# A change to a kernel

A Trainium2 kernel in raw Bass. Each change is traced through the code before it is run; then its result is given, and at the end why.

## The inputs

From the reference program:

~~~python
kernel_name = 'mk_seq_postln_d2_jaxref_r8_24f7cb'
~~~

The reference program's inputs, by name, type and shape:

~~~text
L0_attn_x: float32 [4, 1024, 128]
L0_attn_Wqkv: float32 [384, 128]
L0_attn_bqkv: float32 [384]
L0_attn_Wproj: float32 [128, 128]
L0_attn_bproj: float32 [128]
L0_ffn_router_w: float32 [128, 14]
L0_ffn_rms_w: float32 [14, 128]
L0_ffn_w1: float32 [14, 128, 256]
L0_ffn_w2: float32 [14, 256, 128]
L0_ffn_rms_w_s: float32 [2, 128]
L0_ffn_w1_s: float32 [2, 128, 256]
L0_ffn_w2_s: float32 [2, 256, 128]
L1_attn_w_qkv: float32 [128, 384]
L1_attn_b_qkv: float32 [384]
L1_attn_a_q: float32 [8, 16]
L1_attn_b_q: float32 [16, 8]
L1_attn_a_v: float32 [8, 16]
L1_attn_b_v: float32 [16, 8]
L1_attn_w_proj: float32 [128, 128]
L1_attn_b_proj: float32 [128]
L1_ffn_w_gate: float32 [352, 128]
L1_ffn_w_up: float32 [352, 128]
L1_ffn_w_down: float32 [128, 352]
~~~

## The kernel

This version passes the check below. Parts that the changes do not touch are left out, as marked.

~~~python
from contextlib import ExitStack
import concourse.bass as bass
from concourse import mybir
F32 = mybir.dt.float32
BF16 = mybir.dt.bfloat16
F16 = mybir.dt.float16
I32 = mybir.dt.int32
ALU = mybir.AluOpType
ACT = mybir.ActivationFunctionType
AX = mybir.AxisListType
P = 128
ROWS, SEQ, C = 4, 1024, 128
TILES = ROWS * SEQ // P
JT = SEQ // P
H, HD = 16, 8
SCALE = HD ** -0.5
LN_EPS = 1e-5
CHUNK = 512
CHUNKS = ROWS * SEQ // CHUNK
# ... lines 20 to 22 left out
        self.eng, self.sem, self.base, self.k = eng, sem, 0, 0
# ... lines 24 to 29 left out
class Scope:
    def __init__(self, nc, ctx, tag):
        self.nc, self.ctx, self.tag = nc, ctx, tag
    def sb(self, name, shape, dtype=F32):
        return self.ctx.enter_context(self.nc.sbuf_tensor(f"{self.tag}_{name}", shape, dtype))
    def ps(self, name, shape, dtype=F32):
        return self.ctx.enter_context(self.nc.psum_tensor(f"{self.tag}_{name}", shape, dtype))
    def sem(self, name):
        return self.ctx.enter_context(self.nc.semaphore(f"{self.tag}_{name}"))
    def block(self):
        return self.ctx.enter_context(self.nc.Block())
def wait_count(eng, sem, count):
    if not (isinstance(count, int) and count <= 0):
        eng.wait_ge(sem, count)
def layer_norm_scale(dve, chain, stats, mean, rstd, tmp):
    half = P // 2
# ... lines 46 to 50 left out
    chain(dve.scalar_tensor_tensor(out=tmp[:, :], in0=tmp[:, :], scalar=0.25, in1=tmp[:, :], op0=ALU.mult,
                                   op1=ALU.mult))
    chain(dve.scalar_tensor_tensor(out=rstd[:, :], in0=rstd[:, :], scalar=1.0 / (2 * half), in1=tmp[:, :],
                                   op0=ALU.mult, op1=ALU.add))
# ... lines 55 to 65 left out
        ident = s.sb("ident", [P, P])
# ... lines 67 to 69 left out
        scores = s.sb("scores", [P, ROWS, ROWS, H])
        probs = s.sb("probs", [P, ROWS, ROWS, H])
        peak = s.sb("peak", [P, ROWS, H])
# ... lines 73 to 85 left out
        cleared = s.sem("cleared")
# ... lines 87 to 172 left out
            def exponent(j):
                sc.wait_ge(scores_ready, j + 1)
                wait_count(sc, pv_ready, j)
                sc.activation(probs[:, :, :, :], scores[:, :, :, :], ACT.Exp, scale=SCALE).then_inc(exp_ready, 1)
# ... lines 177 to 200 left out
            def weigh_values(j):
                pool.wait_ge(probs_ready, j + 1)
                wait_count(pool, heads_ready, j)
                for n in range(ROWS):
                    p_n = probs[:, n, :, :].rearrange("p m h -> p (m h)").unsqueeze(2).to_broadcast([P, ROWS * H, HD])
                    v = qkv[:, j, :, 2 * C:3 * C].rearrange("p m (h d) -> p m h d", d=HD)
                    o = pool.tensor_tensor(pv[:, n, :, :].rearrange("p m (h d) -> p (m h) d", d=HD),
                                           p_n, v, ALU.mult)
                o.then_inc(pv_ready, 1)
# ... lines 210 to 324 left out
EXPERTS = ROUTED + SHARED
HT = HIDDEN // P
# ... lines 327 to 332 left out
        self.peak = s.sb("peak", [P, 2, EXPERTS])
# ... lines 334 to 363 left out
        ident = s.sb("ident", [P, P])
# ... lines 365 to 370 left out
        minus = s.sb("minus", [P, EXPERTS])
        top = s.sb("top", [2 * EXPERTS, 1])
# ... lines 373 to 507 left out
        self.prob, self.left, self.hit, self.place, self.chosen = [
            s.sb(name, [P, TILES, ROUTED]) for name in ("prob", "left", "hit", "place", "chosen")]
        self.peak, self.first, self.total = [s.sb(name, [P, TILES]) for name in ("peak", "first", "total")]
def choose_experts(dve, chain, r, rms, logits, index, gates, down_inverse, shifted, exp_ready):
    prob, left, hit, place, chosen, peak, first, total = (
        r.prob, r.left, r.hit, r.place, r.chosen, r.peak, r.first, r.total)
# ... lines 514 to 525 left out
        chain(dve.scalar_tensor_tensor(out=place[:, :, :], in0=rank, scalar=-16.0, in1=hit[:, :, :],
                                       op0=ALU.add, op1=ALU.mult))
# ... lines 528 to 543 left out
INNER = 352
FB = 16
IB = INNER // FB
IT = 3
# ... lines 548 to 552 left out
    chain(dve.tensor_reduce(scale, values, AX.X, ALU.max, apply_absolute_value=True))
# ... lines 554 to 567 left out
def load_ffn_weights(sp, a, w_all, w_in):
    for i, name in enumerate(("w_gate", "w_up")):
        for t in range(IT):
            at = (i * IT + t) * P
# ... lines 572 to 585 left out
def stage_experts(nc, a, act, moe, w_all):
    with ExitStack() as ctx:
# ... lines 588 to 594 left out
        unit = s.sb("unit", [P, 2])
# ... lines 596 to 617 left out
        unit_set = s.sem("unit_set")
# ... lines 619 to 664 left out
        def _(pe):
            def up(e, slot, c):
# ... lines 667 to 670 left out
                at = slice(c * CHUNK, (c + 1) * CHUNK)
                for k in range(HT):
# ... lines 673 to 676 left out
                    mm = pe.matmul(out, w1_lo[:, slot, cols], moe.h_hi[:, at], start=False, stop=True)
                mm.then_inc(up_done, 1)
            def down(e, slot, c):
# ... lines 680 to 682 left out
                for t in range(TPC):
                    out = down_ps[c % 2][:, t, :]
                    cols = slice(t * P, (t + 1) * P)
                    for k in range(HT):
                        first, last = k == 0, k == HT - 1
                        pe.matmul(out, hidden_hi[:, c % 4, k, cols], w2_hi[:, slot, k, :], start=first, stop=False)
                        pe.matmul(out, hidden_hi[:, c % 4, k, cols], w2_lo[:, slot, k, :], start=False, stop=False)
                        mm = pe.matmul(out, hidden_lo[:, c % 4, k, cols], w2_hi[:, slot, k, :],
                                       start=False, stop=last)
                mm.then_inc(down_done, 1)
            def two_experts(ee, last=False):
                for slot in range(2):
                    e = 2 * ee + slot
                    for c in range(CHUNKS):
                        more, c2 = divmod(c + 2, CHUNKS)
# ... lines 698 to 707 left out
        def _(sc):
# ... lines 709 to 725 left out
            sc.activation(choice.prob[:, :, :], choice.prob[:, :, :], ACT.Exp).then_inc(exp_ready, 1)
# ... lines 727 to 733 left out
        def _(dve):
            chain = Chain(dve, dve_step)
            def keep_low(e, c):
                dve.wait_ge(hi_ready, CHUNKS * e + c + 1)
                dve.scalar_tensor_tensor(out=hidden_lo[:, c % 4, :, :].rearrange("p k x -> p (k x)"),
# ... lines 739 to 741 left out
                                         op0=ALU.mult, op1=ALU.subtract).then_inc(lo_ready, 1)
            def add(e, c):
# ... lines 744 to 746 left out
                for t in range(TPC):
                    tile = TPC * c + t
                    last = dve.scalar_tensor_tensor(
                        out=act[:, tile, :], in0=down_ps[c % 2][:, t, :], scalar=gates[:, tile, bass.ds(e, 1)],
                        in1=act[:, tile, :], op0=ALU.mult, op1=ALU.add)
                last.then_inc(added, 1)
# ... lines 753 to 767 left out
            one_expert(0, first=True)
# ... lines 769 to 772 left out
            with dve.Fori(1 + PIECES, EXPERTS - 1) as e:
# ... lines 774 to 780 left out
            add_last(CHUNKS - 1)
            vector_norm(dve, chain, act, stats, mean, rstd, shift, tmp, norm)
TERMS = 3
PAIRS = ROWS * H // 2
# ... lines 785 to 805 stand in the diff
        s = Scope(nc, ctx, "hd")
        ident = s.sb("ident", [P, P])
        mask = s.sb("mask", [P, P])
        w_k = s.sb("w_k", [P, C])
# ... lines 810 to 816 left out
        w_q = s.sb("w_q", [P, C])
        w_v = s.sb("w_v", [P, C])
        b_q = s.sb("b_q", [P, 1])
        b_v = s.sb("b_v", [1, C])
# ... lines 821 to 827 stand in the diff
        loaded = s.sem("loaded")
        lora_done = s.sem("lora_done")
        mix_ready = s.sem("mix_ready")
        folded = s.sem("folded")
# ... lines 832 to 838 left out
        high_ready = s.sem("high_ready")
        terms_ready = s.sem("terms_ready")
        cleared = s.sem("cleared")
        keys_set = s.sem("keys_set")
# ... lines 843 to 846 left out
        def _(sp):
            sp.dma_start(lora_a[:, :, :], a["lora_a"]).then_inc(loaded, 16)
            sp.dma_start(lora_b[:, :, :], a["lora_b"]).then_inc(loaded, 16)
            sp.dma_start(ident[:, :], a["ident"]).then_inc(loaded, 16)
            sp.dma_start(mask[:, :], a["head_mask"]).then_inc(loaded, 16)
            sp.dma_start(w_t[:, :, :], a["l1_w_qv_t"]).then_inc(loaded, 16)
            sp.dma_start(bias_qk[:, :], a["l1_b_qk"]).then_inc(loaded, 16)
            sp.dma_start(bias_v[:, :], a["l1_b_v"]).then_inc(loaded, 16)
            sp.dma_start(w_k[:, :], a["l1_w_k"]).then_inc(loaded, 16)
            def store(row, slot):
# ... lines 857 to 867 stand in the diff
                for slot in range(2):
                    store(row, slot)
        @block.tensor
        def _(pe):
            pe.wait_ge(loaded, 16 * LOADS)
            for i in range(2):
                mm = pe.matmul(qk_ps[0][:, i, 0:C], lora_a[:, i, :], lora_b[:, i, :], start=True, stop=True)
            mm.then_inc(lora_done, 1)
# ... lines 876 to 880 left out
            def turn(c, slot):
                wait_count(pe, x_kept, c - 1)
                for t in range(TPC):
                    mm = pe.transpose(turn_ps[slot][:, t * P:(t + 1) * P], act[:, TPC * c + t, :], ident[:, :])
                mm.then_inc(turned, 1)
            def project(c, slot):
# ... lines 887 to 892 left out
                for t in range(TPC):
                    pe.matmul(v_ps[slot][:, t, :], x_ch[:, slot, t * P:(t + 1) * P], w_v[:, :],
                              start=True, stop=False)
                    mm = pe.matmul(v_ps[slot][:, t, :], ones[:, :], b_v[:, :], start=False, stop=True)
                mm.then_inc(v_done, 1)
            pe.wait_ge(cleared, 1)
# ... lines 899 to 907 left out
        def _(sc):
            def keep_x(c, slot):
                sc.wait_ge(turned, c + 1)
                sc.activation(x_ch[:, slot, :], turn_ps[slot][:, :], ACT.Copy).then_inc(x_kept, 1)
            def keep_projected(row, slot):
# ... lines 913 to 915 left out
                sc.activation(full[:, slot, 0, :], qk_ps[slot][:, 0, :], ACT.Identity, bias=b_q[:, :],
                              scale=SCALE).then_inc(full_ready, 1)
                sc.activation(full[:, slot, 1, :], qk_ps[slot][:, 1, :], ACT.Identity,
                              bias=bias_qk[:, 1:2]).then_inc(full_ready, 1)
                sc.wait_ge(v_done, c + 1)
                sc.activation(vals[:, slot * TPC:(slot + 1) * TPC, bass.ts(row, 8), :]
                              .rearrange("p k q d -> p k (q d)"), v_ps[slot][:, :, :], ACT.Copy).then_inc(v_kept, 1)
# ... lines 923 to 928 left out
            with sc.Fori(1, ROWS - 1) as row:
                keep_x(2 * row + 1, 1)
                keep_projected(row, 0)
                keep_x(2 * row + 2, 0)
                keep_projected(row, 1)
            keep_x(CHUNKS - 1, 1)
            keep_projected(ROWS - 1, 0)
            keep_projected(ROWS - 1, 1)
        @block.gpsimd
# ... lines 938 to 954 stand in the diff
                chain(dve.scalar_tensor_tensor(out=mix[:, i, :], in0=qk_ps[0][:, i, 0:C], scalar=LORA_SCALE,
                                               in1=mask[:, :], op0=ALU.mult, op1=ALU.mult))
            chain(dve.tensor_tensor(mix[:, 0, :], mix[:, 0, :], ident[:, :], ALU.add))
            dve.tensor_tensor(mix[:, 1, :], mix[:, 1, :], ident[:, :], ALU.add).then_inc(mix_ready, 1)
# ... lines 959 to 961 left out
            chain(dve.tensor_scalar(b_q[:, :], v_ps[0][:, 0, 0:1], SCALE, None, ALU.mult))
            dve.tensor_copy(b_v[:, :], v_ps[1][0:1, 0, :]).then_inc(w_ready, 1)
            PER_CHUNK = 2
            def split(row, slot):
# ... lines 966 to 975 stand in the diff
            with dve.Fori(1, ROWS) as row:
                for slot in range(2):
                    chain.start(first + (2 * row - 2 + slot) * PER_CHUNK)
                    split(row, slot)
def take_quotients(dve, mixed, row, numer, denom, row_in, inverse_ready, mixed_ready, done=0):
    dve.wait_ge(row_in, 32)
    for half in range(2):
        at = slice(half * CHUNK, (half + 1) * CHUNK)
        dve.reciprocal(denom[:, at], denom[:, at]).then_inc(inverse_ready, 1)
        dve.wait_ge(inverse_ready, 2 * row + half + 1 - done)
        dve.tensor_tensor(mixed[:, row, at], numer[:, at], denom[:, at], ALU.mult).then_inc(mixed_ready, 1)
def stage_attention(nc, a, act, vals, mixed, queries, keys, q_dram, k_dram, o_dram, terms_out, pair_in,
                    identf, w_proj, proj_in):
    with ExitStack() as ctx:
# ... lines 990 to 996 stand in the diff
        out_sb = s.sb("out_sb", [P, 2, CHUNK])
# ... lines 998 to 1007 stand in the diff
        ident_ready = s.sem("ident_ready")
        cleared = s.sem("cleared")
# ... lines 1010 to 1021 stand in the diff
        out_stored = [s.sem(f"out_stored{i}") for i in range(2)]
        inverse_ready = s.sem("inverse_ready")
# ... lines 1024 to 1037 stand in the diff
                for hh in range(2):
                    for half in range(2):
                        at = VCOLS * (2 * hh + half)
                        sp.dma_start(o_dram[bass.ds(2 * q + hh, 1), :, half * CHUNK:(half + 1) * CHUNK],
                                     out_sb[at:at + 2 * HD, slot % 2, :]).then_inc(out_stored[slot % 2], 16)
            sp.dma_start(identf[:, :], a["ident"]).then_inc(ident_in, 16)
            sp.dma_start(w_proj[:, :], a["l1_w_proj"]).then_inc(proj_in, 16)
# ... lines 1045 to 1061 stand in the diff
            with sp.Fori(1, ITERS - 1) as i:
                for slot in range(SLOTS):
                    step(i, slot, False)
            for half in range(2):
                sp.wait_ge(out_stored[half], EARLY * (PAIRS // ROWS) // 2 * 64)
            for row in range(EARLY):
                for to, at in ((numer, 0), (denom, HD)):
                    sp.dma_start(to[:, row, :], o_dram[row * H:(row + 1) * H, at:at + HD, :]
                                 ).then_inc(row_back[row], 16)
            for slot in range(SLOTS):
                step(ITERS - 1, slot, True)
            for half in range(2):
# ... lines 1074 to 1129 stand in the diff
                        mm = pe.matmul(out_ps[at:at + VCOLS, :], values[:, slot % 2, kt, hh, :],
                                       weights[:, kt % 2, hh, half * CHUNK:(half + 1) * CHUNK],
                                       start=(kt == 0), stop=(kt == KT - 1), skip_group_check=True)
# ... lines 1133 to 1172 stand in the diff
                for slot in range(SLOTS):
                    step(i, slot, False)
            for slot in range(SLOTS):
# ... lines 1176 to 1256 stand in the diff
        LATE = ROWS - EARLY
        numer = s.sb("numer", [P, LATE, SEQ])
        denom = s.sb("denom", [P, LATE, SEQ])
        stats = s.sb("stats", [P, TILES, 6])
# ... lines 1261 to 1264 left out
        total_ps = [s.ps(f"total_ps{i}", [P, TPC, C]) for i in range(8)]
# ... lines 1266 to 1274 left out
        def _(sp):
            for row in range(EARLY, ROWS):
                for to, at in ((numer, 0), (denom, HD)):
                    sp.dma_start(to[:, row - EARLY, :], o_dram[row * H:(row + 1) * H, at:at + HD, :]
                                 ).then_inc(row_in[row - EARLY], 16)
        @block.tensor
        def _(pe):
            pe.wait_ge(proj_in, 16)
            for c in range(CHUNKS):
                wait_count(pe, mixed_ready, c + 1 - 2 * EARLY)
                for t in range(TPC):
                    at = (TPC * c + t) * P % SEQ
                    pe.matmul(total_ps[c][:, t, :], ident[:, :], act[:, TPC * c + t, :], start=True, stop=False)
                    mm = pe.matmul(total_ps[c][:, t, :], mixed[:, c // 2, at:at + P], w_proj[:, :],
                                   start=False, stop=True)
                mm.then_inc(projected, 1)
        @block.scalar
        def _(sc):
            for c in range(CHUNKS):
                sc.wait_ge(projected, c + 1)
                sc.activation(act[:, c * TPC:(c + 1) * TPC, :], total_ps[c][:, :, :], ACT.Copy).then_inc(summed, 1)
# ... lines 1296 to 1308 left out
def stage_ffn(nc, a, act, w_all, out):
    with ExitStack() as ctx:
        s = Scope(nc, ctx, "ff")
        ident = s.sb("ident", [P, P])
# ... lines 1313 to 1334 left out
        out_ps = s.ps("out_ps", [P, TPC, C])
        ident_in = s.sem("ident_in")
        cleared = s.sem("cleared")
# ... lines 1338 to 1379 left out
        def _(sp):
            sp.dma_start(ident[:, :], a["ident"]).then_inc(ident_in, 16)
            store_normed(sp, act, out, norm)
        @block.gpsimd
        def _(pool):
# ... lines 1385 to 1407 left out
            def step(c, slot):
                if here(c):
                    round_h(c, slot)
                if here(c + 2):
                    scale_x(c + 2, slot)
                if here(c):
                    scale_h(c, slot, range(0, 1))
                if here(c + 1):
                    divide_h(c + 1, 1 - slot)
                if here(c + 3):
                    divide_x(c + 3, 1 - slot)
                if here(c):
                    scale_h(c, slot, range(1, TPC))
# ... lines 1421 to 1423 left out
        def _(pe):
            def turn_x(c, slot):
                wait_count(pe, x_kept, c)
                pe.wait_ge(x_ready, c + 1)
                for t in range(TPC):
                    mm = pe.transpose(turn_ps[:, t * P:(t + 1) * P], x_q[:, slot, t, :], ident[:, :])
                mm.then_inc(x_turned, 1)
            def gate_up(c, slot):
                pe.wait_ge(x_kept, c + 1)
                for t in range(TPC):
                    wait_count(pe, gu_kept, TPC * c + t - 1)
                    for i in range(2):
                        mm = pe.matmul(gu_ps[t % 2][:, i, 0:INNER], x_ch[:, slot, t * P:(t + 1) * P],
                                       w_gu[:, i, 0:INNER], start=True, stop=True)
                    mm.then_inc(gu_done, 1)
            def turn_h(c, slot, t):
                pe.wait_ge(h_ready, TPC * c + t + 1)
                wait_count(pe, h_kept, TPC * c + t - 1)
                for k in range(IT):
                    mm = pe.transpose(h_ps[t % 2][:, k * P:(k + 1) * P], inner[:, slot, t, k * P:(k + 1) * P],
                                      ident[:, :])
                mm.then_inc(h_turned, 1)
            def down(c, slot, t):
# ... lines 1447 to 1451 left out
                for k in range(IT):
                    w = inner_width(k)
                    mm = pe.matmul(out_ps[:, t, :], h_ch[0:w, slot, t, k * P:(k + 1) * P], w_down[0:w, k, :],
# ... lines 1455 to 1457 left out
            def step(c, slot):
                if here(c + 2):
                    turn_x(c + 2, slot)
                    gate_up(c + 2, slot)
                if here(c):
                    turn_h(c, slot, 0)
                    turn_h(c, slot, 1)
                    for t in range(2, TPC):
                        turn_h(c, slot, t)
                        down(c, slot, t - 2)
                    down(c, slot, TPC - 2)
                    down(c, slot, TPC - 1)
            pe.wait_ge(ident_in, 16)
            for i in range(2):
                for t in range(IT):
                    at = (i * IT + t) * P
                    pe.transpose(gu_ps[0][:, i, t * P:(t + 1) * P], w_all[:, at:at + P], ident[:, :])
            for t in range(IT):
                w = inner_width(t)
                at = (2 * IT + t) * P
                mm = pe.transpose(h_ps[0][0:w, t * P:(t + 1) * P], w_all[:, at:at + w], ident[:, :])
# ... lines 1479 to 1483 left out
        def _(sc):
            def keep_x(c, slot):
                sc.wait_ge(x_turned, c + 1)
                sc.activation(x_ch[:, slot, :], turn_ps[:, :], ACT.Copy).then_inc(x_kept, 1)
            def gates(c, slot):
                wait_count(sc, inner_ready, c - 1)
                for t in range(TPC):
                    sc.wait_ge(gu_done, TPC * c + t + 1)
                    sc.activation(gate[:, slot, t, :], gu_ps[t % 2][:, 0, 0:INNER], ACT.Silu)
                    sc.activation(up[:, slot, t, :], gu_ps[t % 2][:, 1, 0:INNER], ACT.Copy).then_inc(gu_kept, 1)
            def keep_h(c, slot):
                for t in range(TPC):
                    sc.wait_ge(h_turned, TPC * c + t + 1)
                    sc.activation(h_ch[:, slot, t, :], h_ps[t % 2][:, 0:IT * P], ACT.Copy).then_inc(h_kept, 1)
            def keep_sum(c):
                sc.wait_ge(down_done, c + 1)
                sc.activation(act[:, bass.ts(c, TPC), :], out_ps[:, :, :], ACT.Copy).then_inc(summed, 1)
            def step(c, slot):
                if here(c + 2):
                    keep_x(c + 2, slot)
                    gates(c + 2, slot)
                if here(c):
                    keep_h(c, slot)
                    keep_sum(c)
            sc.wait_ge(w_turned, 1)
            for i in range(2):
                sc.activation(w_gu[:, i, :], gu_ps[0][:, i, 0:IT * P], ACT.Copy).then_inc(w_kept, 1)
            sc.activation(w_down[:, 0:IT - 1, :], h_ps[0][:, 0:(IT - 1) * P].rearrange("p (k c) -> p k c", c=C),
                          ACT.Copy).then_inc(w_kept, 1)
            sc.activation(w_down[0:TAIL, IT - 1, :], h_ps[0][0:TAIL, (IT - 1) * P:IT * P],
                          ACT.Copy).then_inc(w_kept, 1)
# ... lines 1515 to 1517 left out
        def _(dve):
# ... lines 1519 to 1543 left out
            def step(c, slot):
                if not isinstance(c, int):
                    chain.start(steady + PER * (c - first_steady))
                if here(c):
                    push_h(c, slot)
                if here(c + 2):
                    round_x(c + 2, slot)
                if here(c + 1):
                    multiply(c + 1, 1 - slot)
                    scale_of_h(c + 1, 1 - slot)
                if here(c + 3):
                    scale_of_x(c + 3, 1 - slot)
                if here(c - 1):
                    statistics(c - 1)
# ... lines 1558 to 1596 left out
def build(nc, a, out):
    with ExitStack() as ctx:
        act = ctx.enter_context(nc.sbuf_tensor("act", [P, TILES, C], F32))
        w_all = ctx.enter_context(nc.sbuf_tensor("w_all", [P, WC], F32))
# ... lines 1601 to 1605 left out
        q_dram = nc.dram_tensor("q_terms", (ROWS * C, TERMS, SEQ), BF16).ap()
        k_dram = nc.dram_tensor("k_terms", (ROWS * C, TERMS, SEQ), BF16).ap()
        o_dram = nc.dram_tensor("heads_out", (ROWS * H, 2 * HD, SEQ), F32).ap()
        with ExitStack() as attn:
            vals = attn.enter_context(nc.sbuf_tensor("vals", [P, KT, PAIRS, 2 * HD], F32))
            mixed = attn.enter_context(nc.sbuf_tensor("mixed", [P, ROWS, SEQ], F32))
            ident = attn.enter_context(nc.sbuf_tensor("identity", [P, P], F32))
# ... lines 1613 to 1620 stand in the diff
                stage_attention(nc, a, act, vals, mixed, queries, keys, q_dram, k_dram, o_dram,
                                terms_out, pair_in, ident, w_proj, proj_in)
            stage_project(nc, act, mixed, o_dram, ident, w_proj, proj_in)
        stage_ffn(nc, a, act, w_all, out)
        return
        with ExitStack() as inner:
            stored = inner.enter_context(nc.semaphore("stored"))
            block = inner.enter_context(nc.Block())
# ... lines 1629 to 1632 left out
def kernel(**inputs):
# ... lines 1634 to 1640 left out
    out = nc.dram_tensor("out", (ROWS * SEQ, C), F32, kind="ExternalOutput").ap()
    build(nc, a, out)
    r = run_bass_kernel_spmd(nc, [arrays], core_ids=[0])
    return np.asarray(r.results[0]["out"]).reshape(ROWS, SEQ, C)
~~~

## The check

Each version is built for the chip and then run in the instruction-level simulator with its race detector on. The run must end, and the outputs must be finite and agree with the reference within bounds. A version can fail by a data race, a semaphore race, a deadlock, NaN or inf, wrong values, a read of memory that it has not written, or a refusal by the build. The simulator fills memory that was never written with NaN and refuses most reads of bytes that still belong to an earlier tile.

## Change 1, to the kernel above

~~~diff
--- before.py
+++ after.py
@@ -785,21 +785,24 @@
 LORA_R, LORA_SCALE = 16, 2.0
 KT = JT
 SLOTS = 4
-STACK = TERMS * TERMS * HD
-SHIFT = 96
+HEAD_ROWS = P // 2
+CROSS = 4 * HD
+STACK = 6 * HD
+SHIFTED = STACK + 2
 EARLY = ROWS - 1
 VCOLS = 32
 def load_pair(sp, queries, keys, q_dram, k_dram, i, slot, pair_in):
     for hh in range(2):
         channels = bass.ts(2 * (SLOTS * i + slot) + hh, HD)
-        sp.dma_start(keys[0:STACK, slot, hh, :],
-                     k_dram[channels, :, :].rearrange("d t x -> (d t) x").unsqueeze(0)
-                     .to_broadcast([TERMS, HD * TERMS, SEQ])).then_inc(pair_in, 16)
-        for r in range(TERMS):
-            to = slice(r * HD * TERMS, (r + 1) * HD * TERMS)
-            sp.dma_start(queries[to, slot, hh, :], q_dram[channels, r:r + 1, :].to_broadcast([HD, TERMS, SEQ])
+        for part in range(2):
+            cross = slice(HEAD_ROWS * hh + 2 * HD * part, HEAD_ROWS * hh + 2 * HD * (part + 1))
+            sp.dma_start(keys[cross, slot, :], k_dram[channels, 1:3, :]).then_inc(pair_in, 16)
+            sp.dma_start(queries[cross, slot, :], q_dram[channels, part:part + 1, :].to_broadcast([HD, 2, SEQ])
                          ).then_inc(pair_in, 16)
-PAIR_LOADS = 2 * (1 + TERMS) * 16
+        outer = slice(HEAD_ROWS * hh + CROSS, HEAD_ROWS * hh + STACK)
+        sp.dma_start(keys[outer, slot, :], k_dram[channels, 0:2, :]).then_inc(pair_in, 16)
+        sp.dma_start(queries[outer, slot, :], q_dram[channels, 1:3, :]).then_inc(pair_in, 16)
+PAIR_LOADS = 2 * 6 * 16
 ROW_STORES = 2 * 16
 def stage_heads(nc, a, act, vals, queries, keys, q_dram, k_dram, terms_out, pair_in):
     with ExitStack() as ctx:
@@ -821,7 +824,7 @@
         x_ch = s.sb("x_ch", [P, 2, CHUNK])
         full = s.sb("full", [P, 2, 2, CHUNK])
         rest = s.sb("rest", [P, 2, 2, CHUNK])
-        terms = s.sb("terms", [P, 2, TERMS, 2, CHUNK], BF16)
+        terms = s.sb("terms", [P, 2, 2 * TERMS, CHUNK], BF16)
         turn_ps = [s.ps(f"turn_ps{i}", [P, CHUNK]) for i in range(2)]
         qk_ps = [s.ps(f"qk_ps{i}", [P, 2, CHUNK]) for i in range(2)]
         v_ps = [s.ps(f"v_ps{i}", [P, TPC, C]) for i in range(2)]
@@ -857,11 +860,10 @@
                 sp.wait_ge(terms_ready, 2 * row + slot + 1)
                 for part, dram in ((0, q_dram), (1, k_dram)):
                     sp.dma_start(dram[bass.ts(row, C), :, slot * CHUNK:(slot + 1) * CHUNK],
-                                 terms[:, slot, :, part, :]).then_inc(terms_out[slot], 16)
+                                 terms[:, slot, part * TERMS:(part + 1) * TERMS, :]).then_inc(terms_out[slot], 16)
             for row in range(2):
                 for slot in range(2):
                     store(row, slot)
-            sp.wait_ge(cleared, 2)
             sp.wait_ge(keys_set, 1)
             load_pair(sp, queries, keys, q_dram, k_dram, 0, 0, pair_in[0])
             with sp.Fori(2, ROWS) as row:
@@ -938,17 +940,16 @@
         def _(pool):
             def last_term(c, slot):
                 pool.wait_ge(high_ready, c + 1)
-                pool.tensor_tensor(terms[:, slot, 2, :, :], rest[:, slot, :, :], terms[:, slot, 1, :, :],
+                pool.tensor_tensor(terms[:, slot, 2:4, :], rest[:, slot, :, :], terms[:, slot, 0:6:5, :],
                                    ALU.subtract).then_inc(terms_ready, 1)
             pool.memset(ones[:, :], 1.0).then_inc(cleared, 1)
-            pool.memset(queries[:, :, :, :], 0.0).then_inc(cleared, 1)
             with pool.Fori(0, ROWS) as row:
                 for slot in range(2):
                     last_term(2 * row + slot, slot)
         @block.vector
         def _(dve):
             chain = Chain(dve, dve_step)
-            dve.memset(keys[:, :, :, :], 1.0).then_inc(keys_set, 1)
+            dve.memset(keys[:, :, :], 1.0).then_inc(keys_set, 1)
             dve.wait_ge(loaded, 16 * LOADS)
             dve.wait_ge(lora_done, 1)
             for i in range(2):
@@ -966,10 +967,10 @@
                 c = 2 * row + slot
                 dve.wait_ge(full_ready, 2 * c + 2)
                 wait_count(dve, terms_out[slot], ROW_STORES * row)
-                chain(dve.tensor_copy(terms[:, slot, 0, :, :], full[:, slot, :, :]))
-                chain(dve.tensor_tensor(rest[:, slot, :, :], full[:, slot, :, :], terms[:, slot, 0, :, :],
+                chain(dve.tensor_copy(terms[:, slot, 1:5:3, :], full[:, slot, :, :]))
+                chain(dve.tensor_tensor(rest[:, slot, :, :], full[:, slot, :, :], terms[:, slot, 1:5:3, :],
                                         ALU.subtract))
-                dve.tensor_copy(terms[:, slot, 1, :, :], rest[:, slot, :, :]).then_inc(high_ready, 1)
+                dve.tensor_copy(terms[:, slot, 0:6:5, :], rest[:, slot, :, :]).then_inc(high_ready, 1)
             split(0, 0)
             split(0, 1)
             first = chain.k
@@ -990,7 +991,8 @@
         s = Scope(nc, ctx, "at")
         ident = s.sb("ident", [P, P], BF16)
         values = s.sb("values", [P, 2, KT, 2, VCOLS])
-        peak = s.sb("peak", [P, 2, KT])
+        peak = s.sb("peak", [P, 2, 2, 2, KT])
+        top = s.sb("top", [P, 2, 2, KT])
         minus = s.sb("minus", [P, 2, 2, KT], BF16)
         rows = s.sb("rows", [4 * KT, P], BF16)
         weights = s.sb("weights", [P, 2, 2, SEQ])
@@ -998,10 +1000,10 @@
         b_proj = s.sb("b_proj", [P, C])
         numer = s.sb("numer", [P, EARLY, SEQ])
         denom = s.sb("denom", [P, EARLY, SEQ])
-        score_ps = [s.ps(f"score_ps{i}", [P, SEQ]) for i in range(2)]
-        key_ps = [s.ps(f"key_ps{i}", [P, CHUNK]) for i in range(2)]
+        BANKS = 3
+        score_ps = [s.ps(f"score_ps{i}", [P, 2, CHUNK]) for i in range(2)]
+        key_ps = [s.ps(f"key_ps{i}", [P, CHUNK]) for i in range(BANKS)]
         out_ps = s.ps("out_ps", [P, CHUNK])
-        row_ps = s.ps("row_ps", [P, P], BF16)
         ident_in = s.sem("ident_in")
         bias_in = s.sem("bias_in")
         row_back = [s.sem(f"row_back{i}") for i in range(EARLY)]
@@ -1010,12 +1012,11 @@
         rows_in = [s.sem(f"rows_in{i}") for i in range(SLOTS)]
         score_done = s.sem("score_done")
         peak_done = s.sem("peak_done")
-        minus_step = s.sem("minus_step")
+        top_ready = s.sem("top_ready")
+        minus_high = s.sem("minus_high")
         minus_ready = s.sem("minus_ready")
-        rows_turned = s.sem("rows_turned")
-        rows_kept = s.sem("rows_kept")
-        key_done = s.sem("key_done")
-        exp_done = s.sem("exp_done")
+        tile_made = s.sem("tile_made")
+        tile_used = s.sem("tile_used")
         values_ready = s.sem("values_ready")
         pv_done = s.sem("pv_done")
         out_kept = s.sem("out_kept")
@@ -1024,14 +1025,23 @@
         mixed_ready = s.sem("mixed_ready")
         block = s.block()
         ITERS = PAIRS // SLOTS
-        LEAD = 11
-        TURN = 5
+        LEAD = 13
+        TURN = 4
+        TURNED = 4 * (TURN + 2) + 2
+        RING = 4 * KT + 1
+        UNITS = 2 * KT
+        def place(j):
+            return j + (j >= TURNED)
+        def made(q, at, last):
+            return 1 + RING * q + at - (1 if last and at > TURNED else 0)
         @block.sync
         def _(sp):
-            def send_rows(i, slot):
-                sp.wait_ge(rows_kept, SLOTS * i + slot + 1)
-                sp.dma_start(queries[SHIFT:SHIFT + 2, slot, :, :].rearrange("r h (q t) -> r (h q) t", t=P),
-                             rows[:, :]).then_inc(rows_in[slot], 16)
+            def send_rows(q, i, slot):
+                sp.wait_ge(tile_used, 1 if isinstance(q, int) and q == 0 else made(q - 1, TURNED, False) + 1)
+                for hh in range(2):
+                    at = HEAD_ROWS * hh + STACK
+                    sp.dma_start(queries[at:at + 2, slot, :].rearrange("r (q t) -> r q t", t=P),
+                                 rows[2 * KT * hh:2 * KT * (hh + 1), :]).then_inc(rows_in[slot], 16)
             def store(i, slot):
                 q = SLOTS * i + slot
                 sp.wait_ge(out_kept, q + 1)
@@ -1045,17 +1055,18 @@
             sp.dma_start(b_proj[:, :], a["l1_b_proj"].partition_broadcast(P)).then_inc(bias_in, 16)
             for slot in range(1, SLOTS - 1):
                 load_pair(sp, queries, keys, q_dram, k_dram, 0, slot, pair_in[slot])
-            send_rows(0, 0)
+            send_rows(0, 0, 0)
             for slot in range(2):
                 sp.wait_ge(terms_out[slot], ROW_STORES * ROWS)
             def step(i, slot, last):
+                q = SLOTS * i + slot
                 ahead = slot + SLOTS - 1
                 if not (last and ahead >= SLOTS):
-                    wait_count(sp, key_done, (SLOTS * i + slot) * KT * 4)
+                    sp.wait_ge(tile_made, made(q, 0, False))
                     to = ahead % SLOTS
                     load_pair(sp, queries, keys, q_dram, k_dram, i + ahead // SLOTS, to, pair_in[to])
                 if not (last and slot == SLOTS - 1):
-                    send_rows(i + (slot + 1) // SLOTS, (slot + 1) % SLOTS)
+                    send_rows(q + 1, i + (slot + 1) // SLOTS, (slot + 1) % SLOTS)
                 store(i, slot)
             for slot in range(SLOTS):
                 step(0, slot, False)
@@ -1074,56 +1085,73 @@
                 sp.wait_ge(out_stored[half], PAIRS // 2 * 64)
         @block.gpsimd
         def _(pool):
-            pool.memset(values[:, :, :, :, HD:2 * HD], 1.0).then_inc(cleared, 1)
-            pool.memset(values[:, :, :, :, 2 * HD:VCOLS], 0.0).then_inc(cleared, 1)
             def stage_values(q, slot):
                 pool.tensor_copy(values[:, slot, :, :, 0:HD],
                                  vals[:, :, bass.ds(q, 1), :].rearrange("p k q (h d) -> p k (q h) d", d=HD)
                                  ).then_inc(values_ready, 1)
+            def negate(q, slot):
+                pool.wait_ge(top_ready, q + 1)
+                wait_count(pool, tile_made, 1 + RING * (q - 1) + TURNED + 1 if not (isinstance(q, int) and q == 0)
+                           else 0)
+                pool.tensor_scalar(minus[:, :, 0, :], top[:, slot, :, :], -1.0, None, ALU.mult).then_inc(minus_high, 1)
+                pool.wait_ge(minus_high, q + 1)
+                pool.scalar_tensor_tensor(out=minus[:, :, 1, :], in0=top[:, slot, :, :], scalar=-1.0,
+                                          in1=minus[:, :, 0, :], op0=ALU.mult,
+                                          op1=ALU.subtract).then_inc(minus_ready, 1)
+            pool.memset(values[:, :, :, :, HD:2 * HD], 1.0).then_inc(cleared, 1)
+            pool.memset(values[:, :, :, :, 2 * HD:VCOLS], 0.0).then_inc(cleared, 1)
             stage_values(0, 0)
             stage_values(1, 1)
             pool.wait_ge(bias_in, 16)
             pool.tensor_tensor(act[:, :, :], act[:, :, :], b_proj[:, :].unsqueeze(1).to_broadcast([P, TILES, C]),
                                ALU.add)
+            negate(0, 0)
+            negate(1, 1)
             with pool.Fori(1, PAIRS // 2) as qq:
                 for slot in range(2):
                     pool.wait_ge(pv_done, KT * (2 * qq + slot - 1))
                     stage_values(2 * qq + slot, slot)
+                    negate(2 * qq + slot, slot)
         @block.tensor
         def _(pe):
-            def scores(i, slot, n, half, first=False):
-                m = (SLOTS * i + slot) * 2 * KT + n
-                hh, qt = divmod(n, KT)
-                if n == 0 and half == 0:
+            def scores(i, slot, n, first=False):
+                q = SLOTS * i + slot
+                qt, half = divmod(n, 2)
+                if n == 0:
                     pe.wait_ge(pair_in[slot], PAIR_LOADS * (i + 1))
-                if half == 0 and not first:
-                    pe.wait_ge(peak_done, m - 1)
-                mm = pe.matmul(score_ps[n % 2][:, half * CHUNK:(half + 1) * CHUNK],
-                               queries[0:SHIFT, slot, hh, qt * P:(qt + 1) * P],
-                               keys[0:SHIFT, slot, hh, half * CHUNK:(half + 1) * CHUNK], start=True, stop=True)
-                if half == 1:
-                    mm.then_inc(score_done, 1)
-            def turn_rows(i, slot):
+                if not first:
+                    pe.wait_ge(peak_done, q * UNITS + n - 1)
+                for hh in range(2):
+                    at = HEAD_ROWS * hh
+                    mm = pe.matmul(score_ps[half][:, hh, :], queries[at:at + STACK, slot, qt * P:(qt + 1) * P],
+                                   keys[at:at + STACK, slot, half * CHUNK:(half + 1) * CHUNK],
+                                   start=True, stop=True)
+                mm.then_inc(score_done, 1)
+            def turn_rows(q, at, first=False):
+                bank = at % BANKS
+                pe.wait_ge(minus_ready, q + 1)
+                if not first:
+                    pe.wait_ge(tile_used, made(q - 1, at - BANKS, False) + 1)
+                pe.transpose(key_ps[bank][0:4 * KT, 0:P // 2].bitcast(BF16),
+                             minus[:, :, :, :].rearrange("p h s q -> p (h s q)"), ident[:, :]).then_inc(tile_made, 1)
+            def by_key(i, slot, kt, n, last, first=False):
                 q = SLOTS * i + slot
-                wait_count(pe, rows_kept, q)
-                pe.wait_ge(minus_ready, q + 1)
-                pe.transpose(row_ps[0:4 * KT, :], minus[:, :, :, :].rearrange("p s h q -> p (s h q)"),
-                             ident[:, :]).then_inc(rows_turned, 1)
-            def by_key(i, slot, kt, n, first=False):
-                hh, half = divmod(n, 2)
+                half, hh = divmod(n, 2)
+                at = place(4 * kt + n)
                 if kt == 0 and n == 0:
-                    pe.wait_ge(rows_in[slot], 16 * (i + 1))
+                    pe.wait_ge(rows_in[slot], 32 * (i + 1))
                 if not first:
-                    pe.wait_ge(exp_done, ((SLOTS * i + slot) * KT + kt) * 4 + n - 1)
-                pe.matmul(key_ps[half][:, :], keys[0:SHIFT + 2, slot, hh, kt * P:(kt + 1) * P],
-                          queries[0:SHIFT + 2, slot, hh, half * CHUNK:(half + 1) * CHUNK],
-                          start=True, stop=True).then_inc(key_done, 1)
-            def weigh_values(i, slot, kt):
+                    pe.wait_ge(tile_used, made(q, at - BANKS, last) + 1)
+                lines = slice(HEAD_ROWS * hh, HEAD_ROWS * hh + SHIFTED)
+                pe.matmul(key_ps[at % BANKS][:, :], keys[lines, slot, kt * P:(kt + 1) * P],
+                          queries[lines, slot, half * CHUNK:(half + 1) * CHUNK],
+                          start=True, stop=True).then_inc(tile_made, 1)
+            def weigh_values(i, slot, kt, last):
                 q = SLOTS * i + slot
                 if kt == 0:
                     pe.wait_ge(values_ready, q + 1)
                     wait_count(pe, out_kept, q)
-                pe.wait_ge(exp_done, (q * KT + kt + 1) * 4)
+                pe.wait_ge(tile_used, made(q, place(4 * kt + 3), last) + 1)
                 for hh in range(2):
                     for half in range(2):
                         at = VCOLS * (2 * hh + half)
@@ -1133,40 +1161,34 @@
                 mm.then_inc(pv_done, 1)
             pe.wait_ge(cleared, 2)
             for n in range(2 * LEAD):
-                if n == 2 * KT:
+                if n == UNITS + 2:
                     pe.wait_ge(ident_ready, 1)
-                    turn_rows(0, 0)
-                for half in range(2):
-                    scores(0, n // (2 * KT), n % (2 * KT), half, first=(n == 0))
+                    turn_rows(0, BANKS - 1, first=True)
+                scores(0, n // UNITS, n % UNITS, first=(n < 2))
             for n in range(4):
-                by_key(0, 0, 0, n, first=(n < 2))
+                by_key(0, 0, 0, n, False, first=(n < 2))
+            for n in range(2):
+                by_key(0, 0, 1, n, False)
             def step(i, slot, last):
                 for kt in range(KT):
-                    ends = last and slot == SLOTS - 1 and kt == KT - 1
-                    i1, s1, kt1 = i, slot, kt + 1
-                    if kt1 == KT:
-                        i1, s1, kt1 = i + (slot + 1) // SLOTS, (slot + 1) % SLOTS, 0
-                    ahead, kt2 = divmod(kt + LEAD, KT)
-                    i2, s2 = i + (slot + ahead) // SLOTS, (slot + ahead) % SLOTS
-                    more = not (last and slot + ahead >= SLOTS)
-                    if more:
-                        scores(i2, s2, 2 * kt2, 0)
-                    if not ends:
-                        by_key(i1, s1, kt1, 0)
-                    if more:
-                        scores(i2, s2, 2 * kt2, 1)
-                        scores(i2, s2, 2 * kt2 + 1, 0)
-                    if not ends:
-                        by_key(i1, s1, kt1, 1)
+                    def tile(ahead, n):
+                        more, k = divmod(kt + ahead, KT)
+                        if not (last and slot + more >= SLOTS):
+                            by_key(i + (slot + more) // SLOTS, (slot + more) % SLOTS, k, n,
+                                   last and (slot + more) == SLOTS - 1)
+                    def unit(half):
+                        more, k = divmod(kt + LEAD, KT)
+                        if not (last and slot + more >= SLOTS):
+                            scores(i + (slot + more) // SLOTS, (slot + more) % SLOTS, 2 * k + half)
+                    tile(1, 2)
+                    weigh_values(i, slot, kt, last and slot == SLOTS - 1)
+                    tile(1, 3)
+                    unit(0)
+                    tile(2, 0)
+                    tile(2, 1)
+                    unit(1)
                     if kt == TURN and not (last and slot == SLOTS - 1):
-                        turn_rows(i + (slot + 1) // SLOTS, (slot + 1) % SLOTS)
-                    if more:
-                        scores(i2, s2, 2 * kt2 + 1, 1)
-                    if not ends:
-                        by_key(i1, s1, kt1, 2)
-                    weigh_values(i, slot, kt)
-                    if not ends:
-                        by_key(i1, s1, kt1, 3)
+                        turn_rows(SLOTS * i + slot + 1, TURNED)
             for slot in range(SLOTS):
                 step(0, slot, False)
             with pe.Fori(1, ITERS - 1) as i:
@@ -1176,81 +1198,72 @@
                 step(ITERS - 1, slot, True)
         @block.scalar
         def _(sc):
-            def exponent(i, slot, kt, first=False, between=None):
-                g = (SLOTS * i + slot) * KT + kt
-                for hh in range(2):
-                    if hh == 1 and between is not None:
-                        keep_rows(*between)
-                    for half in range(2):
-                        sc.wait_ge(key_done, 4 * g + 2 * hh + half + 1)
-                        if hh == 0 and half == 0 and not first:
-                            sc.wait_ge(pv_done, g - 1)
-                        sc.activation(weights[:, kt % 2, hh, half * CHUNK:(half + 1) * CHUNK], key_ps[half][:, :],
-                                      ACT.Exp).then_inc(exp_done, 1)
-            def keep_rows(i, slot, first=False):
+            def exponent(q, kt, n, last):
+                half, hh = divmod(n, 2)
+                at = place(4 * kt + n)
+                sc.wait_ge(tile_made, made(q, at, last) + 1)
+                if n == 0 and not (isinstance(q, int) and q == 0 and kt < 2):
+                    sc.wait_ge(pv_done, q * KT + kt - 1)
+                sc.activation(weights[:, kt % 2, hh, half * CHUNK:(half + 1) * CHUNK], key_ps[at % BANKS][:, :],
+                              ACT.Exp).then_inc(tile_used, 1)
+            def keep_rows(i, slot, at, first=False):
                 q = SLOTS * i + slot
-                sc.wait_ge(rows_turned, q + 1)
+                sc.wait_ge(tile_made, 1 if first else made(q - 1, at, False) + 1)
                 if not first:
-                    before = 16 * (i + 1) if slot else 16 * i
-                    wait_count(sc, rows_in[(slot - 1) % SLOTS], before)
-                sc.activation(rows[:, :], row_ps[0:4 * KT, :], ACT.Copy).then_inc(rows_kept, 1)
-            keep_rows(0, 0, first=True)
-            exponent(0, 0, 0, True)
-            def step(i, slot, last):
+                    wait_count(sc, rows_in[(slot - 1) % SLOTS], 32 * (i + 1) if slot else 32 * i)
+                sc.activation(rows[:, :], key_ps[at % BANKS][0:4 * KT, 0:P // 2].bitcast(BF16),
+                              ACT.Copy).then_inc(tile_used, 1)
+            def keep_out(q, slot):
+                sc.wait_ge(pv_done, KT * (q + 1))
+                wait_count(sc, out_stored[slot], 32 * (q - slot))
+                sc.activation(out_sb[:, slot, :], out_ps[:, :], ACT.Copy).then_inc(out_kept, 1)
+            keep_rows(0, 0, BANKS - 1, first=True)
+            def step(i, slot, last, first=False):
+                q = SLOTS * i + slot
+                ends = last and slot == SLOTS - 1
                 for kt in range(KT):
-                    ends = last and slot == SLOTS - 1
-                    after = (i + (slot + 1) // SLOTS, (slot + 1) % SLOTS)
-                    if kt < KT - 1:
-                        exponent(i, slot, kt + 1, between=after if kt == TURN and not ends else None)
-                    elif not ends:
-                        exponent(*after, 0)
+                    for n in range(4):
+                        if 4 * kt + n == TURNED and not ends:
+                            keep_rows(i + (slot + 1) // SLOTS, (slot + 1) % SLOTS, TURNED)
+                        if kt == 0 and n == 3 and not first:
+                            keep_out(q - 1, (slot - 1) % 2)
+                        exponent(q, kt, n, ends)
             for slot in range(SLOTS):
-                step(0, slot, False)
+                step(0, slot, False, first=(slot == 0))
             with sc.Fori(1, ITERS - 1) as i:
                 for slot in range(SLOTS):
                     step(i, slot, False)
             for slot in range(SLOTS):
                 step(ITERS - 1, slot, True)
+            keep_out(PAIRS - 1, 1)
         @block.vector
         def _(dve):
             dve.wait_ge(ident_in, 16)
             dve.tensor_copy(ident[:, :], identf[:, :]).then_inc(ident_ready, 1)
-            BEHIND = LEAD // KT + 1
-            def keep_out(q, slot):
-                dve.wait_ge(pv_done, KT * (q + 1))
-                wait_count(dve, out_stored[slot], 32 * (q - slot))
-                dve.tensor_copy(out_sb[:, slot, :], out_ps[:, :]).then_inc(out_kept, 1)
-            def maxima(q, slot, first=False):
-                for n in range(2 * KT):
-                    hh, qt = divmod(n, KT)
-                    if n == 2 * (LEAD % KT) and not first:
-                        keep_out(q - BEHIND, (slot - BEHIND) % 2)
-                    dve.wait_ge(score_done, q * 2 * KT + n + 1)
-                    if n == 0:
-                        wait_count(dve, minus_ready, q)
-                    dve.tensor_reduce(peak[:, hh, qt:qt + 1], score_ps[n % 2][:, :], AX.X,
+            def highest(q, slot):
+                dve.wait_ge(peak_done, UNITS * (q + 1))
+                wait_count(dve, minus_ready, q - 1)
+                dve.tensor_tensor(top[:, slot, :, :], peak[:, slot, 0, :, :], peak[:, slot, 1, :, :],
+                                  ALU.max).then_inc(top_ready, 1)
+            def maxima(q, slot):
+                for n in range(UNITS):
+                    qt, half = divmod(n, 2)
+                    if n == 1 and not (isinstance(q, int) and q == 0):
+                        highest(q - 1, 1 - slot)
+                    dve.wait_ge(score_done, q * UNITS + n + 1)
+                    dve.tensor_reduce(peak[:, slot, half, :, qt:qt + 1], score_ps[half][:, :, :], AX.X,
                                       ALU.max).then_inc(peak_done, 1)
-                dve.wait_ge(peak_done, 2 * KT * (q + 1))
-                wait_count(dve, rows_turned, q)
-                dve.tensor_scalar(minus[:, 0, :, :], peak[:, :, :], -1.0, None, ALU.mult).then_inc(minus_step, 1)
-                dve.wait_ge(minus_step, q + 1)
-                dve.scalar_tensor_tensor(out=minus[:, 1, :, :], in0=peak[:, :, :], scalar=-1.0,
-                                         in1=minus[:, 0, :, :], op0=ALU.mult,
-                                         op1=ALU.subtract).then_inc(minus_ready, 1)
             def quotients(row):
                 take_quotients(dve, mixed, row, numer[:, row, :], denom[:, row, :], row_back[row],
                                inverse_ready, mixed_ready)
-            BEFORE = 4
-            for q in range(BEFORE):
-                maxima(q, q % 2, first=(q < BEHIND))
-            with dve.Fori(BEFORE // 2, PAIRS // 2) as qq:
+            for q in range(2):
+                maxima(q, q)
+            with dve.Fori(1, PAIRS // 2) as qq:
                 for slot in range(2):
                     maxima(2 * qq + slot, slot)
-            quotients(0)
-            keep_out(PAIRS - 2, 0)
-            for row in range(1, EARLY):
+            highest(PAIRS - 1, 1)
+            for row in range(EARLY):
                 quotients(row)
-            keep_out(PAIRS - 1, 1)
 def stage_project(nc, act, mixed, o_dram, ident, w_proj, proj_in):
     with ExitStack() as ctx:
         s = Scope(nc, ctx, "pj")
@@ -1613,8 +1626,8 @@
             w_proj = attn.enter_context(nc.sbuf_tensor("w_proj", [P, C], F32))
             proj_in = attn.enter_context(nc.semaphore("proj_in"))
             with ExitStack() as stacks:
-                queries = stacks.enter_context(nc.sbuf_tensor("queries", [P, SLOTS, 2, SEQ], BF16))
-                keys = stacks.enter_context(nc.sbuf_tensor("keys", [P, SLOTS, 2, SEQ], BF16))
+                queries = stacks.enter_context(nc.sbuf_tensor("queries", [P, SLOTS, SEQ], BF16))
+                keys = stacks.enter_context(nc.sbuf_tensor("keys", [P, SLOTS, SEQ], BF16))
                 terms_out = [stacks.enter_context(nc.semaphore(f"terms_out{i}")) for i in range(2)]
                 pair_in = [stacks.enter_context(nc.semaphore(f"pair_in{i}")) for i in range(SLOTS)]
                 stage_heads(nc, a, act, vals, queries, keys, q_dram, k_dram, terms_out, pair_in)
~~~

### Trace

1. Hunks in diff order.
 - Constants and `load_pair`: heads at partitions 0 and 64, `STACK` = 48, `SHIFTED` = 50, six DMAs per head, `PAIR_LOADS` = 192.
 - `stage_heads`: `terms` becomes [P, 2, 6, CHUNK]; the store slice, `last_term` and `split` are re-indexed; the `queries` memset and its wait go; the `keys` memset loses a dimension.
 - `stage_attention` buffers: `peak` [P,2,2,2,KT], new `top`, three `key_ps` banks, `row_ps` gone.
 - Semaphores: `top_ready`, `minus_high`, `tile_made`, `tile_used` replace `minus_step`, `rows_turned`, `rows_kept`, `key_done`, `exp_done`.
 - `place`, `made`, `LEAD` = 13, `TURN` = 4, `TURNED` = 26, `RING` = 33, `UNITS` = 16.
 - sync: `send_rows` makes two DMAs and `step` has new waits.
 - gpsimd: `negate` takes over the write of `minus`.
 - tensor: `scores`, `turn_rows`, `by_key`, `weigh_values` and the step order.
 - scalar: `exponent`, `keep_rows`, `keep_out`. vector: `highest`, `maxima`.
 - `build`: `queries` and `keys` halve to [P, SLOTS, SEQ].

2. Terms. `terms[:, slot, 1:5:3, :]` is indices 1 and 4 (high parts), `0:6:5` is 0 and 5 (middle), `2:4` is 2 and 3 (low). So q holds [middle, high, low] and k holds [low, high, middle]. The cross loads pair q middle and q high each with k[1:3] = high, middle; the outer load pairs q[1:3] = high, low with k[0:2] = low, high. These are the six largest products, each once. Six DMAs times two heads times 16 is 192, equal to `PAIR_LOADS`.

3. Are rows read that nobody writes after the `queries` memset went? `scores` reads 0..47 and 64..111, filled by the loads. `by_key` reads two more rows per head: in `keys` they hold 1.0 from the memset, in `queries` they come from `send_rows` at `HEAD_ROWS * hh + STACK`. Rows 50..63 are never read. `keys_set` still precedes the first load. Closed.

4. First load from DRAM: `load_pair(..., 0, 0, ...)` follows `store(1, slot)`, which waits `terms_ready` of 3 and 4. Those come after the vector engine's wait on `terms_out[slot]` at `ROW_STORES * 1`. Row 0 is therefore in DRAM.

5. PSUM. `score_ps` takes 2 × 2 banks, `key_ps` 3, `out_ps` 1: eight, the count the Trainium skill gives per partition. The skill warns against two row tiles writing one bank at the same time. In `scores`, `hh` selects a separate 2 KiB half of the tile, hence a separate bank. In `by_key` the banks rotate and reuse waits on `tile_used`. Closed.

6. Numbering of `tile_made`. The first `turn_rows(0, BANKS - 1, first=True)` makes it 1. The start-up `by_key` calls make six tiles, j = 0..5, so 7. Step q=0 issues four tiles per `kt`: j = 6,7,8,9 at kt=0 gives 11, kt=1 gives 15, kt=2 gives 19, kt=3 gives 23, kt=4 (j = 22..25) gives 27. Then `if kt == TURN` runs `turn_rows(1, 26)`, which would be increment 28. `made(0, 26, False)` = 27 is its zero-based index, so the scheme agrees.

7. Bank reuse in the ring. 33 is divisible by 3, so bank `at % 3` continues across pairs. Tile at=2 of q=0 waits `tile_used` ≥ `made(0,-1)+1` = 1, the first turn, which lay in bank 2. In the last pair at=29 waits `made(31,26,True)+1`, which is the tile at place 27: later than needed, but made earlier on PE. Closed.

8. Scalar order. `keep_rows` at j=26 waits `tile_made` ≥ `made(q-1, 26)+1`, which is 28 for pair 1, and sits between the exponents of j=25 and j=26, as on PE. `keep_out(q-1)` at n=3 waits `pv_done` ≥ 8q; PE issues the last `weigh_values` of q-1 right after tile j=2 of q, and it needs only the exponents of q-1. No cycle there.

9. `rows` and `send_rows`. The transpose turns columns ordered (h s q) into rows 16h+8s+q; `rows[2 * KT * hh:2 * KT * (hh + 1), :]` sends 16 rows to two partitions of 8×128. Each pair adds 32 to `rows_in`, which `by_key` waits for. Consistent.

10. Vector. `maxima(0)` does sixteen reductions; `maxima(1)` does n=0, then `highest(0, 0)` waits `peak_done` ≥ 16 and posts `top_ready` = 1. PE issues units 16 and 17 before the first turn, so the data arrives. After PE's remaining units of the prologue and later steps, `highest(1, 1)` runs inside `maxima(2)` at n=1. Its wait on `minus_ready` is `q - 1` = 0, skipped. Unit 0 of pair 2 is number 32, issued by `unit(0)` at kt=3 of step 0 (kt + 13 = 16), so `top_ready` can reach 2.

11. `negate` on gpsimd. For q=0: `pool.wait_ge(top_ready, 1)`, the `tile_made` wait is skipped with 0, `minus_ready` becomes 1. PE's first turn (`pe.wait_ge(minus_ready, 1)`) proceeds.

12. `negate(1, 1)`. Does its `tile_made` wait protect the previous reader of `minus`? The previous reader is the turn of pair 0, increment 1. The code waits `1 + RING * (q - 1) + TURNED + 1` = 1 + 0 + 26 + 1 = 28. By step 6, increment 28 is `turn_rows(1, TURNED)`, the turn of pair 1 itself.

13. What does that turn need? `pe.wait_ge(minus_ready, q + 1)` with q=1 is `minus_ready` ≥ 2. The second increment of `minus_ready` comes only from the `scalar_tensor_tensor` in `negate(1, 1)`, which stands after the 28 wait; the vector engine's old writers of `minus_ready` were removed. PE, gpsimd and their semaphores form a cycle.

14. Could `tile_made` reach 28 some other way? Only `turn_rows` and `by_key` increment it, both on PE in program order. The tile after the turn, j=26 in kt=5, stands behind the blocked turn. So `tile_made` stops at 27 and `minus_ready` at 1. Scalar then stops in `keep_rows` at 28, sync in `send_rows(1, ...)` waiting `tile_used` ≥ 28, and vector later on scores. The wait does not depend on timing. For a later q the expression names `made(q-1, 26)+1` again, the turn of q, so the loop has the same cycle.

15. Other places. `top` and `peak` alternate by slot, and `highest` waits `peak_done` of its whole pair before reading. `tensor_scalar` and `scalar_tensor_tensor` on gpsimd read only SBUF, so the ban on PSUM operands there is respected; whether gpsimd takes the latter form the Trainium skill does not say. The bf16 view of `key_ps` is 64 fp32 columns, 128 bf16 elements, matching the [32, 128] transpose. SBUF use falls, since `queries` and `keys` halve.

16. Weighing: data layout, banks and ring counts hold. The cycle between `negate(1, 1)` (needs `tile_made` 28) and `turn_rows(1, 26)` (needs `minus_ready` 2) is certain on every schedule and is met in the first pair, before any output is stored. A build refusal of a gpsimd operand form is only possible. The forecast is a run that stops in a deadlock.

Verdict before the run: it deadlocks (chance of passing: 3 in 100).

### Result

The version was refused by the build.

~~~text
ValueError: I-4784: Engine Pool is invalid for TensorScalarPtr instruction. Must be DVE. A scalar_tensor_tensor runs only on the Vector engine (DVE), and the compiler refuses the program. Use nc.vector.scalar_tensor_tensor
  line 1634, in build: stage_attention(nc, a, act, vals, mixed, queries, keys, q_dram, k_dram, o_dram,
  line 1086, in stage_attention: @block.gpsimd
  line 1108, in _: negate(0, 0)
  line 1098, in negate: pool.scalar_tensor_tensor(out=minus[:, :, 1, :], in0=top[:, slot, :, :], scalar=-1.0,
~~~

## Trying a fix

The message names `pool.scalar_tensor_tensor` in `negate` (line 1098, reached from `negate(0, 0)` at 1108): that form runs only on the Vector engine. The change moved it to gpsimd; step 15 left its legality open. Gpsimd needs another way to make the low part. If `keys` is set to -1.0, its two extra rows per head carry the sign: `minus` can hold the rounded maximum and `top` minus that, with a plain subtract like `last_term`'s. This keeps the work off the Vector engine. The deadlock of steps 12 to 14 would come next: `negate(1, 1)` waits for 28, the turn of pair 1. It needs 1, the turn of pair 0; from pair 2 on, it needs `made(q - 2, TURNED, False) + 1`.

~~~diff
--- before.py
+++ after.py
@@ -950,5 +950,5 @@
         def _(dve):
             chain = Chain(dve, dve_step)
-            dve.memset(keys[:, :, :], 1.0).then_inc(keys_set, 1)
+            dve.memset(keys[:, :, :], -1.0).then_inc(keys_set, 1)
             dve.wait_ge(loaded, 16 * LOADS)
             dve.wait_ge(lora_done, 1)
@@ -1092,11 +1092,9 @@
             def negate(q, slot):
                 pool.wait_ge(top_ready, q + 1)
-                wait_count(pool, tile_made, 1 + RING * (q - 1) + TURNED + 1 if not (isinstance(q, int) and q == 0)
-                           else 0)
-                pool.tensor_scalar(minus[:, :, 0, :], top[:, slot, :, :], -1.0, None, ALU.mult).then_inc(minus_high, 1)
+                wait_count(pool, tile_made, q if isinstance(q, int) else made(q - 2, TURNED, False) + 1)
+                pool.tensor_copy(minus[:, :, 0, :], top[:, slot, :, :]).then_inc(minus_high, 1)
                 pool.wait_ge(minus_high, q + 1)
-                pool.scalar_tensor_tensor(out=minus[:, :, 1, :], in0=top[:, slot, :, :], scalar=-1.0,
-                                          in1=minus[:, :, 0, :], op0=ALU.mult,
-                                          op1=ALU.subtract).then_inc(minus_ready, 1)
+                pool.tensor_tensor(minus[:, :, 1, :], top[:, slot, :, :], minus[:, :, 0, :],
+                                   ALU.subtract).then_inc(minus_ready, 1)
             pool.memset(values[:, :, :, :, HD:2 * HD], 1.0).then_inc(cleared, 1)
             pool.memset(values[:, :, :, :, 2 * HD:VCOLS], 0.0).then_inc(cleared, 1)
~~~

Gpsimd now uses only `tensor_copy` and `tensor_tensor`, both used there elsewhere. Loads overwrite every `keys` row that `scores` reads, so -1.0 reaches only the two shift rows per head, and negation commutes with rounding. The new wait names the previous turn: counts 1, 28, 61, each issued before the turn that needs the new `minus`. Left over is a further fault that the refusal hid, in the row-tiled matmuls or the left-out lines; passing is more likely. Chance of passing: 77 in 100.

The patched version passed the check.

The run confirms that the build accepts `negate` and that the patched version ends with right values; it was not run on a chip. The patch cures the refusal; the sign now comes from the `keys` memset, so `minus` holds the maximum itself, in two parts, and not its negative. The new wait was not tested alone, nor the deadlock. "Gpsimd now uses only" two forms is false: `pool.memset` remains; the two are `negate`'s. Rows 50 to 63 and 114 to 127 of `keys` also keep -1.0, but no matmul reads them.

## Why change 1 failed

An instruction form has to be legal on the engine that issues it. The message gives this rule for `scalar_tensor_tensor`. In the kernel before the change the same form stood as `dve.scalar_tensor_tensor(out=minus[:, 1, :, :]`, and that engine protected it. For the second fault the rule is that a wait guarding a buffer has to cover its previous reader; it may name a later event, but never one that needs the data about to be written.

The trace in hindsight. Step 15 raised the right question and left it open: "whether gpsimd takes the latter form". Step 16 then ranked a refusal as "only possible", below the deadlock. A refusal comes before any wait can block, so an open question about an operand form is to be settled before a cycle at run time. The printed code gave a hint: every other printed `scalar_tensor_tensor` is called on `dve`, and the diff moves this one from `dve` to `pool`.

Steps 11 to 14 recount correctly. The cycle follows from the code but was never run, since the build stopped first, and the patched version does not have it. Step 16's "run that stops in a deadlock" is the false forecast. Step 10 calls the `minus_ready` wait of `highest(1, 1)` skipped; its count is a loop expression, so `wait_count` emits it, and a wait for 0 passes at once.

To carry over. When a change moves an instruction to another engine or adds one, settle first whether that engine accepts that instruction form, before counting its semaphores.
